# A change to a kernel

A Trainium2 kernel in raw Bass. Each change is traced through the code before it is run; then its result is given, and at the end why.

## The inputs

From the reference program:

~~~python
kernel_name = 'mk_adj_preln_d2_adj_r2_2c888b'
_drawn_inputs = setup_inputs
def setup_inputs(seed: int=0):
    np.random.seed(seed)
    _w = jnp.asarray
    def _rec_inputs():
        import jax
        import jax.numpy as jnp
        _gk = jax.random.key(seed)
        x = -0.001003 + 1 * jax.random.normal(jax.random.fold_in(_gk, 1), (6144, 128), jnp.float32)
        _a = jax.random.bernoulli(jax.random.fold_in(_gk, 2), 0.000325521, (6144, 6144))
        adj = _a.astype(jnp.int32)
        return (x, adj)
    x, adj = _rec_inputs()
    def _L0_gnn_setup():
        import jax, jax.numpy as jnp
        import numpy as np
        M = 6144
        N = 6144
        D = 128
        TEMPERATURE = 0.07
        NEG_PAD = jnp.float32(-2 ** 32 + 1)
        key = jax.random.key(seed)
        k1, k2, k3, k4 = jax.random.split(key, 4)
        xx_anchor = jax.random.normal(k1, (M, D), dtype=jnp.float32)
        inp = jax.random.normal(k2, (N, D), dtype=jnp.float32)
        adj = (jax.random.uniform(k3, (M, N)) < 0.002).astype(jnp.int32)
        limit = jnp.sqrt(6.0 / (D + D)).astype(jnp.float32)
        weight = jax.random.uniform(k4, (D, D), minval=-limit, maxval=limit, dtype=jnp.float32)
        return {'xx_anchor': xx_anchor, 'input': inp, 'adj': adj, 'weight': weight}
    _L0_gnn_all = _L0_gnn_setup()
    _L0_gnn_in = {k: v for k, v in _L0_gnn_all.items() if k in ('input', 'weight')}
    del _L0_gnn_all
    def _L1_gnn_setup():
        import jax, jax.numpy as jnp
        import numpy as np
        N = 4096
        IN = 128
        OUT = 128
        THR = 0.0001
        ALPHA = 0.2
        NEG = -1000000000.0
        key = jax.random.key(seed)
        k1, k2, k3, k4 = jax.random.split(key, 4)
        inp = jax.random.normal(k1, (N, IN), jnp.float32)
        W = jax.random.normal(k2, (IN, OUT), jnp.float32) * (1.414 * np.sqrt(2.0 / (IN + OUT)))
        a = jax.random.normal(k3, (2 * OUT, 1), jnp.float32) * (1.414 * np.sqrt(2.0 / (2 * OUT + 1)))
        adj = jax.random.randint(k4, (N, N), 0, 2, jnp.int32)
        return {'input': inp, 'W': W, 'a': a, 'adj': adj, 'M': N}
    _L1_gnn_all = _L1_gnn_setup()
    _L1_gnn_in = {k: v for k, v in _L1_gnn_all.items() if k in ('W', 'a')}
    del _L1_gnn_all
    return {'x': x, 'adj': adj, 'L0_gnn_input': _L0_gnn_in['input'], 'L0_gnn_weight': _L0_gnn_in['weight'], 'L1_gnn_W': _L1_gnn_in['W'], 'L1_gnn_a': _L1_gnn_in['a']}
def setup_inputs(seed=0):
    import zlib
    import numpy as np
    out = dict(_drawn_inputs(seed))
    spreads = {}
    factors = {}
    for name, (base, spread) in spreads.items():
        noise = np.random.default_rng([zlib.crc32(name.encode()), seed]).standard_normal(out[name].shape)
        drawn = base * np.exp(spread * noise) if base else spread * noise
        out[name] = jnp.asarray(drawn.astype(out[name].dtype))
    for name, factor in factors.items():
        out[name] = (out[name] * factor).astype(out[name].dtype)
    return out
~~~

## The kernel

This version passes the check below. Parts that the changes do not touch are left out, as marked.

~~~python
import concourse.bass as bass
from concourse import mybir
import itertools
from contextlib import ExitStack
F32 = mybir.dt.float32
BF16 = mybir.dt.bfloat16
I32 = mybir.dt.int32
U32 = mybir.dt.uint32
U8 = mybir.dt.uint8
F8 = mybir.dt.float8e4
ALU = mybir.AluOpType
ACT = mybir.ActivationFunctionType
AX = mybir.AxisListType.X
P = 128
EPS = 1e-5
TEMPERATURE = 0.07
# ... lines 17 to 44 left out
def dense_path(nc, x, adj, inp, w0, w1, a, out):
    N, D = x.shape
    T = N // P
    C = 512
    NC = N // C
    Q = C // P
# ... lines 51 to 54 left out
    with ExitStack() as ctx:
        def sb(name, shape, dt=F32):
            return ctx.enter_context(nc.sbuf_tensor("d_" + name, shape, dt))
        def sem(name):
            return ctx.enter_context(nc.semaphore("d_" + name))
        x_all = sb("x_all", [P, T, D])
# ... lines 61 to 71 left out
        ident = sb("ident", [P, P])
        zero_c = sb("zero_c", [P, 1])
# ... lines 74 to 79 left out
        hid = sb("hid", [P, D])
        hid_t = sb("hid_t", [P, P])
        proj_t = sb("proj_t", [P, P])
        src_all = sb("src_all", [P, T])
# ... lines 84 to 100 left out
        loaded, chain = sem("loaded"), sem("chain")
        ident_z, ident_r, ones_r = sem("ident_z"), sem("ident_r"), sem("ones_r")
        bcast_r = sem("bcast_r")
        with nc.Block() as block:
            @block.sync
            def _(sp):
                sp.dma_start(x_all[:], x_v).then_inc(loaded, 16)
                sp.dma_start(values[:], inp_v).then_inc(loaded, 16)
                sp.dma_start(w_sb[:, 0, :], w0).then_inc(loaded, 16)
                sp.dma_start(w_sb[:, 1, :], w1).then_inc(loaded, 16)
                sp.dma_start(a_sb[:], a_v, allow_slow_non_contiguous=True).then_inc(loaded, 16)
                sp.wait_ge(loaded, 80)
            @block.gpsimd
            def _(pool):
                pool.memset(ident[:], 0.0).then_inc(ident_z, 1)
# ... lines 116 to 118 left out
                pool.affine_select(out=ident[:], in_=ident[:], compare_op=ALU.not_equal, fill=1.0, base=0,
                                   pattern=[[-1, P]], channel_multiplier=1).then_inc(ident_r, 1)
# ... lines 121 to 138 left out
        with nc.Block() as block:
            key_loaded, key_turned, key_kept = sem("key_loaded"), sem("key_turned"), sem("key_kept")
            @block.sync
            def _(sp):
                sp.sem_inc(key_turned, 1)
                with sp.Fori(0, T) as t:
                    sp.wait_ge(key_turned, t + 1)
                    sp.dma_start(key_in[:], inp_v[:, t, :]).then_inc(key_loaded, 16)
            @block.tensor
            def _(pe):
                pe.wait_ge(ident_r, 1)
                pe.sem_inc(key_kept, 1)
                with pe.Fori(0, T) as t:
                    pe.wait_ge(key_loaded, t * 16 + 16)
                    pe.wait_ge(key_kept, t + 1)
                    nc.tensor.transpose(tp_ps[0][:, 0:P], key_in[:], ident[:]).then_inc(key_turned, 1)
            @block.scalar
            def _(act):
                with act.Fori(0, T) as t:
                    act.wait_ge(key_turned, t + 2)
                    nc.scalar.copy(keys_t[:, bass.ds(t * P, P)], tp_ps[0][:, 0:P]).then_inc(key_kept, 1)
        def attention(layer):
# ... lines 161 to 169 left out
            z_r, e_r, row_done = lsem("z_r"), lsem("e_r"), lsem("row_done")
            with nc.Block() as block:
                @block.sync
                def _(sp):
                    sp.sem_inc(adj_used, 1)
                    with sp.Fori(0, T) as t:
                        sp.wait_ge(adj_used, t + 1)
                        sp.dma_start(adj_sb[:], adj[bass.ds(t * P, P), :]).then_inc(adj_loaded, 16)
# ... lines 178 to 187 left out
                def _(dve):
                    link = Chain(dve, chain)
                    with dve.Fori(0, T) as t:
# ... lines 191 to 222 left out
                        nc.vector.tensor_scalar(scores[:], scores[:], row_max[:], None,
                                                ALU.subtract).then_inc(centred, 1)
# ... lines 225 to 238 left out
                        else:
                            link(nc.vector.scalar_tensor_tensor(z[:], out_ps[:, 0:D], factor[:], values[:, t, :],
                                                                ALU.mult, ALU.add))
                            nc.vector.tensor_scalar(zneg[:], z[:], 0.0, None, ALU.min).then_inc(z_r, 1)
                            link(nc.vector.tensor_scalar(z[:], z[:], 0.0, -1.0, ALU.max, ALU.add))
                            dve.wait_ge(e_r, t + 1)
# ... lines 245 to 249 left out
                def _(act):
                    with act.Fori(0, T) as t:
                        if layer == 0:
                            act.wait_ge(hid_turned, t + 1)
                            nc.scalar.copy(hid_t[:], sm_ps[:, 0:P]).then_inc(hid_kept, 1)
                            act.wait_ge(proj_r, t + 1)
                            nc.scalar.copy(proj_t[:], sm_ps[:, P:2 * P]).then_inc(proj_kept, 1)
                        act.wait_ge(centred, t + 1)
                        nc.scalar.activation(scores[:], scores[:], ACT.Exp, bias=zero_c[:],
                                             scale=1.0 if layer else 1.0 / TEMPERATURE,
                                             accum_out=row_sum[:]).then_inc(exp_r, 1)
                        for c in range(NC):
                            act.wait_ge(turned, t * NC + (c + 1))
                            nc.scalar.copy(p_t[:, c % 2, :], tp_ps[c % 2][:]).then_inc(turned_kept, 1)
                        if layer:
                            act.wait_ge(z_r, t + 1)
                            nc.scalar.activation(zneg[:], zneg[:], ACT.Exp, bias=zero_c[:], scale=1.0).then_inc(e_r, 1)
                @block.tensor
                def _(pe):
# ... lines 269 to 275 left out
                    with pe.Fori(0, T) as t:
                        if layer == 0:
                            pe.wait_ge(hid_r, t + 1)
                            nc.tensor.transpose(sm_ps[:, 0:P], hid[:], ident[:]).then_inc(hid_turned, 1)
# ... lines 280 to 311 left out
        with nc.Block() as block:
            @block.vector
            def _(dve):
                link = Chain(dve, chain)
                with dve.Fori(0, T) as t:
                    layer_norm_relu(link, x_all[:, t, :]).then_inc(hid_r, 1)
# ... lines 318 to 323 left out
            def _(pe):
                pe.wait_ge(bcast_r, 1)
                pe.sem_inc(valid_kept, 1)
                with pe.Fori(0, T) as t:
                    pe.wait_ge(hid_r, t + 1)
                    nc.tensor.transpose(tp_ps[0][:, 0:P], hid[:], ident[:]).then_inc(hid_turned, 1)
# ... lines 330 to 340 left out
            def _(act):
                with act.Fori(0, T) as t:
                    act.wait_ge(hid_turned, t + 1)
                    nc.scalar.copy(hid_t[:], tp_ps[0][:, 0:P]).then_inc(hid_kept, 1)
                    act.wait_ge(both_r, t + 1)
                    nc.scalar.copy(values[:, t, :], tp_ps[1][:, 0:P]).then_inc(both_kept, 1)
                    nc.scalar.copy(proj_t[:], tp_ps[1][:, P:2 * P]).then_inc(both_kept, 1)
                    act.wait_ge(parts_r, t + 1)
                    nc.scalar.copy(keys_t[:, bass.ds(t * P, P)], sm_ps[:, 0:P]).then_inc(parts_kept, 1)
                    nc.scalar.copy(src_all[:, bass.ds(t, 1)], sm_ps[:, 2 * P:2 * P + 1]).then_inc(parts_kept, 1)
# ... lines 351 to 353 left out
        with nc.Block() as block:
            @block.sync
            def _(sp):
                sp.dma_start(out_v, x_all[:]).then_inc(stored, 16)
                sp.wait_ge(stored, 16)
def fast_path(nc, x, adj, inp, w0, w1, a, out, overflow):
    N, D = x.shape
    T = N // P
    B = 4
# ... lines 363 to 366 left out
    FOLD = 512
    BLOCKS = N // FOLD
    G = 3
# ... lines 370 to 375 left out
    SLOTS = 16
    BG = B * G
    LW = 2 * SLOTS + 1
    LP = LW + 1
    REC = D + 3
# ... lines 381 to 384 left out
    PIECES = 3
    RW = PIECES * SLOTS
    GAP = 512.0
    Q = 8
# ... lines 389 to 403 left out
    with ctx:
        def sb(name, shape, dt=F32):
            return ctx.enter_context(nc.sbuf_tensor(name, shape, dt))
# ... lines 407 to 410 left out
        x_all = sb("x_all", [P, T, D])
# ... lines 412 to 417 left out
        E = [E0[:]] + [arena[:, i * T * REC:(i + 1) * T * REC].rearrange("p (t c) -> p t c", c=REC) for i in range(2)]
# ... lines 419 to 424 left out
        src_all = sb("src_all", [P, T])
        pen_all = sb("pen_all", [P, T, SLOTS], BF16)
# ... lines 427 to 442 left out
        over_end = sb("over_end", [P, BG])
        over = sb("over", [P, 4])
        over1 = sb("over1", [P, 1])
        below = sb("below", [P, BG, P], BF16)
        pick = sb("pick", [P, BG, 2, SLOTS])
        idx_f = sb("idx_f", [P, BG])
        spare_row = sb("spare_row", [P, B, G])
        no_edge = sb("no_edge", [P, BG])
        X = sb("X", [P, 2, BG, D])
        no_row = sb("no_row", [P, B, P])
        g_r = sb("g_r", [P, B, D])
        g3 = sb("g3", [P, PIECES, B, D], BF16)
        hx = sb("hx", [P, B, D])
        hx_t = sb("hx_t", [P, B, P])
        hid = sb("hid", [P, B, D])
        hid_t = sb("hid_t", [P, B, P])
        RTp = sb("RTp", [P, BG, P])
        s_e = sb("s_e", [P, 2, BG])
        s_w = sb("s_w", [P, BG])
        s3 = sb("s3", [P, BG, PIECES], BF16)
        pick3 = sb("pick3", [P, BG, PIECES, SLOTS], BF16)
        sc = sb("sc", [P, B, SLOTS])
        ex = sb("ex", [P, B, SLOTS])
        mi = sb("mi", [P, B, 2])
        mi_w = sb("mi_w", [P, B, 2])
        mi3 = sb("mi3", [P, B, PIECES, 2], BF16)
        mie = sb("mie", [P, BG, 2])
        d_e = sb("d_e", [P, BG])
        x_e = sb("x_e", [P, BG])
# ... lines 472 to 483 left out
        shift_x = sb("shift_x", [P, T])
        hs = sb("hs", [P, 2, B, REC])
        hs_b = hs[:].rearrange("p q b c -> p (q b c)").bitcast(BF16).rearrange("p (q b c) -> p q b c", q=2, b=B)
        cap = sb("cap", [P, B])
# ... lines 488 to 493 stand in the diff
        tri_le = sb("tri_le", [P, P], BF16)
        bits = sb("bits", [P, BLOCKS, P], BF16)
        key_one = sb("key_one", [P, P], BF16)
        key_add = sb("key_add", [P, FOLD], BF16)
        iota_b = sb("iota_b", [P, P], BF16)
        slot_of = sb("slot_of", [P, BG, SLOTS], BF16)
        half_c = sb("half_c", [P, 1])
        zero_c = sb("zero_c", [P, 1])
# ... lines 502 to 506 left out
        K = [bank("K0"), bank("K1")]
# ... lines 508 to 516 left out
        key_const, pool_const, pool_chain, chain = sem("key_const"), sem("pool_const"), sem("pool_chain"), sem("chain")
        below_r, R_made, RT_made, lists3_r = sem("below_r"), sem("R_made"), sem("RT_made"), sem("lists3_r")
        act_chain = sem("act_chain")
# ... lines 520 to 530 left out
        hid_r, hid_turned, hid_kept, h_r, h_kept, rec_r = (sem(s) for s in (
            "hid_r", "hid_turned", "hid_kept", "h_r", "h_kept", "rec_r"))
        table_stored = [sem("table_stored0"), sem("table_stored1")]
        hx_r, hx_turned, hx_kept, g_made, g_high, g3_r = (sem(s) for s in (
            "hx_r", "hx_turned", "hx_kept", "g_made", "g_high", "g3_r"))
# ... lines 536 to 544 stand in the diff
            return bass.ds(FROM[b] * G, SIZES[b] * G)
        def wait(eng, s, value):
            if value > 0:
                eng.wait_ge(s, value)
        def x_of(b):
# ... lines 550 to 552 left out
        p_e = SB[:, 288:288 + BG]
# ... lines 554 to 557 left out
        def cols(bank_, b):
            return bank_[:, 0:SIZES[b] * D].rearrange("p (b m) -> p b m", m=D)
        def quads(bank_):
            return bank_[:].rearrange("p (b m) -> p b m", b=B)
        X_flat = X[:].rearrange("p q e d -> p (q e d)")
# ... lines 563 to 570 stand in the diff
        cand_w = cand[:].rearrange("p b l e -> p (b l e)")
        above_w = above[:].rearrange("p g b s -> p (g b s)")
        sm = code_f[:, 112:112 + B]
        sc2, vm2, ex2 = (cand_w[:, i * Q * SLOTS:(i + 1) * Q * SLOTS].rearrange("p (t s) -> p t s", s=SLOTS)
                         for i in range(3))
        pk, pk_w = (above_w[:, i * Q * 3:(i + 1) * Q * 3].rearrange("p (t k) -> p t k", k=3) for i in range(2))
        pk3 = above_w[:, 48:48 + Q * PK // 2].bitcast(BF16).rearrange("p (t k) -> p t k", k=PK)
# ... lines 578 to 580 left out
        nval, sm2 = code_f[:, 80:80 + Q], code_f[:, 96:96 + Q]
        RPARTS = [sum((SIZES[k] * G + 3) // 4 for k in range(b)) for b in range(NB + 1)]
        def parts_of(b):
            return RPARTS[b + 1] - RPARTS[b]
        S2 = [W0, W1]
        S3 = [SA, SB]
        att2 = [K[0], K[1], G0, G1]
        def halves(j):
            return [b for b in range(NB) if FROM[b] // B == j]
        def rows4(j):
            return bass.ds(j * B, B)
        def rows8(i):
            return bass.ds(i * Q, Q)
        def edges8(i):
            return bass.ds(i * QG, QG)
        with nc.Block() as block:
            @block.sync
            def _(sp):
                def store(b):
                    sp.wait_ge(rec_r, b + 1)
                    sp.dma_start(table_of(b), hs[:, b % 2, 0:SIZES[b], :]).then_inc(table_stored[b % 2], 16)
                for n in range(NB):
                    for u in range(SIZES[n]):
                        for third in range(G):
                            load = (FROM[n] + u) * G + third
                            wait(sp, signed, load - RING + 1)
                            sp.dma_start(ring[:, load % RING, :],
                                         rows_of(adj, n)[:, u, third * THIRD:(third + 1) * THIRD]
                                         ).then_inc(adj_loaded[load % RING], 16)
                            if load == RING - 1:
                                sp.dma_start(w_sb[:, 0, :], w0).then_inc(w_loaded, 16)
                                sp.dma_start(w_sb[:, 1, :], w1).then_inc(w_loaded, 16)
                                sp.dma_start(a_sb[:, 0:2], a_v, allow_slow_non_contiguous=True).then_inc(w_loaded, 16)
                                full = (NB - 2) * B
                                sp.dma_start(x_all[:, 0:full, :].rearrange("p (b j) d -> p b j d", j=B),
                                             x[0:full * P, :].rearrange("(b p j) d -> p b j d", p=P, j=B)
                                             ).then_inc(x_loaded, 16)
                                for b in (NB - 2, NB - 1):
                                    sp.dma_start(x_all[:, tiles(b), :], rows_of(x, b)).then_inc(x_loaded, 16)
                            if load == 2 * RING - 1:
                                sp.dma_start(inp_sb, inp_v).then_inc(inp_loaded, 16)
# ... lines 622 to 625 left out
                for q in range(2):
                    sp.wait_ge(table_stored[q], 16 * len(range(q, NB, 2)))
                def own(j):
                    for b in halves(j):
                        at = FROM[b] - j * B
                        sp.dma_start(hs[:, j % 2, at:at + SIZES[b], :], table_of(b)).then_inc(h2_r[j % 2], 16)
                own(0)
# ... lines 633 to 639 stand in the diff
                        sp.dma_start(rows_of(out, b), x_all[:, tiles(b), :]).then_inc(out_stored, 16)
                sp.wait_ge(out_stored, 16 * NB)
            @block.gpsimd
            def _(pool):
                link = Chain(pool, pool_chain)
# ... lines 645 to 648 left out
                for b in range(BLOCKS):
                    last = pool.affine_select(out=bits[:, b, :], in_=bits[:, b, :], compare_op=ALU.not_equal,
                                       fill=float(FOLD // 2 << b), base=0, pattern=[[-1, P]], channel_multiplier=1)
# ... lines 652 to 655 left out
                pool.iota(key_add[32:33, :], pattern=[[1, FOLD]], base=-(FOLD // 2), channel_multiplier=0,
                          allow_small_or_imprecise_dtypes=True).then_inc(key_const, 1)
                pool.wait_ge(key_const, 1)
                pool.memset(ident[:], 0.0)
                pool.memset(tri_lt[:], 1.0)
                pool.memset(tri_le[:], 1.0)
                pool.memset(ones[:], 1.0)
                pool.memset(a_sb[:, 2:3], 1.0)
# ... lines 664 to 671 stand in the diff
                pool.affine_select(out=step_of[:], in_=step_of[:], compare_op=ALU.not_equal, fill=-1.0, base=1,
                                   pattern=[[-1, P]], channel_multiplier=1)
                pool.affine_select(out=tri_lt[:], in_=tri_lt[:], compare_op=ALU.is_gt, fill=0.0, base=0,
                                   pattern=[[1, P]], channel_multiplier=-1)
                pool.affine_select(out=tri_le[:], in_=tri_le[:], compare_op=ALU.is_ge, fill=0.0, base=0,
                                   pattern=[[1, P]], channel_multiplier=-1)
                pool.iota(iota_b[:], pattern=[[1, P]], base=0, channel_multiplier=0,
                          allow_small_or_imprecise_dtypes=True)
                pool.iota(spare_row[:], pattern=[[1, B], [THIRD, G]], base=1, channel_multiplier=15,
                          allow_small_or_imprecise_dtypes=True)
                pool.iota(slot_of[:], pattern=[[0, BG], [-1, SLOTS]], base=0, channel_multiplier=1,
# ... lines 683 to 685 left out
                def neighbours(b, first, last):
                    pool.wait_ge(idx_r, b + 1)
                    if b < NB - 1:
                        wait(pool, att_r, b - 1)
# ... lines 690 to 695 left out
                def records(g, first, last):
                    for t in range(first, last):
                        pool.indirect_dma_start(
                            out=E[g][:, t, :], out_offset=None, in_=tables[g],
                            in_offset=bass.IndirectOffsetOnAxis(ap=idx_near[:, t, g:g + 1], axis=0)
                        ).then_inc(E_r[g][t // Q], 16)
# ... lines 702 to 705 left out
                for n in range(1, NB):
                    neighbours(n - 1, 0, BG)
# ... lines 708 to 727 left out
            def _(act):
                link = Chain(act, act_chain)
                act.wait_ge(key_const, 1)
                def convert(n, c):
                    load = FROM[n] * G + c
                    act.wait_ge(adj_loaded[load % RING], (load // RING + 1) * 16)
                    wait(act, folded, load - RING + 1)
                    nc.scalar.activation(sign[:, load % RING, :], ring[:, load % RING, :], ACT.Sign, bias=half_c[:],
                                         scale=1.0, saturate=False).then_inc(signed, 1)
                def hidden_x(b):
                    act.wait_ge(ln_x_r, (FROM[b] + SIZES[b] - 1) // PART + 1)
                    wait(act, hx_turned, b)
                    for t in range(SIZES[b]):
                        tile = FROM[b] + t
                        last = nc.scalar.activation(hx[:, t, :], x_all[:, tile, :], ACT.Relu,
                                                    bias=shift_x[:, tile:tile + 1], scale=rstd_x[:, tile:tile + 1])
                    last.then_inc(hx_r, 1)
                def keep_turned_x(b):
                    act.wait_ge(hx_turned, b + 1)
                    wait(act, g_made, b)
                    nc.scalar.copy(hx_t[:, 0:SIZES[b]], cols(W0, b)).then_inc(hx_kept, 1)
                def keep_high(b):
                    act.wait_ge(g_made, b + 1)
                    wait(act, spread_r, FROM[b])
                    nc.scalar.copy(g3[:, 0, 0:SIZES[b]], cols(W0, b)).then_inc(g_high, 1)
# ... lines 753 to 766 left out
                def keep_h(b):
                    act.wait_ge(h_r, b + 1)
                    wait(act, table_stored[b % 2], 16 * (b // 2))
                    nc.scalar.copy(hs[:, b % 2, 0:SIZES[b], 0:D], cols(W1, b)).then_inc(h_kept, 1)
                def exponent(b):
                    act.wait_ge(centred, b + 1)
                    nc.scalar.activation(ex[:, 0:SIZES[b]], sc[:, 0:SIZES[b]], ACT.Exp, bias=zero_c[:],
                                         scale=1.0 / TEMPERATURE).then_inc(ex_r, 1)
                def exponent_of_edges(b):
                    act.wait_ge(d_r, b + 1)
                    nc.scalar.activation(x_e[:, 0:SIZES[b] * G], d_e[:, 0:SIZES[b] * G], ACT.Exp, bias=zero_c[:],
                                         scale=1.0 / TEMPERATURE).then_inc(exp_e_r, 1)
                def hidden(b):
                    act.wait_ge(ln_r, b + 1)
                    wait(act, hid_turned, b)
                    for t in range(SIZES[b]):
                        last = nc.scalar.activation(hid[:, t, :], x_all[:, FROM[b] + t, :], ACT.Relu,
                                                    bias=shift[:, t:t + 1], scale=rstd[:, t:t + 1])
                    last.then_inc(hid_r, 1)
                def keep_turned(b):
                    act.wait_ge(hid_turned, b + 1)
                    wait(act, h_r, b)
                    nc.scalar.copy(hid_t[:, 0:SIZES[b]], cols(W1, b)).then_inc(hid_kept, 1)
                for n in range(NB + 5):
# ... lines 791 to 820 left out
                    if n == 0:
                        act.wait_ge(wt_r, 1)
                        nc.scalar.copy(w1_t[:], W0[:, 0:P]).then_inc(wt_kept, 1)
                        act.wait_ge(ws_r, 1)
                        nc.scalar.copy(w1_s[:], W0[:, P:P + 3]).then_inc(ws_kept, 1)
                    if n == 1:
# ... lines 827 to 834 stand in the diff
                    nc.scalar.activation(ex2, sc2, ACT.Exp, bias=zero_c[:], scale=1.0).then_inc(ex2_r, 1)
                def exponent2_of_edges(i):
                    act.wait_ge(d2_r, i + 1)
                    nc.scalar.activation(x2_e, u_e.rearrange("p t g -> p (t g)"), ACT.Exp, bias=zero_c[:],
                                         scale=1.0).then_inc(exp2_e_r, 1)
# ... lines 840 to 849 left out
            def _(dve):
# ... lines 851 to 856 left out
                tt, ts, stt = nc.vector.tensor_tensor, nc.vector.tensor_scalar, nc.vector.scalar_tensor_tensor
                copy = nc.vector.tensor_copy
# ... lines 859 to 866 left out
                def decode(b):
# ... lines 868 to 871 left out
                    copy(code_f[:, 0:w], kk)
# ... lines 873 to 875 left out
                    link(ts(col_f[:, 0:w], col_i[:, 0:w], float(1 - (BIAS_E + KEY_BITS) * FOLD), None, ALU.add))
                    for level in range(LEVELS):
                        ts(exp_i[:, 0:w], code_f[:, 0:w].bitcast(I32), 23, None, ALU.logical_shift_right)
                        link(ts(top_i[:, 0:w], code_f[:, 0:w].bitcast(I32), 0x7F800000, None, ALU.bitwise_and))
                        stt(cand[:, 0:size, level, :], exp_i[:, 0:w].rearrange("p (b e) -> p b e", b=size), float(FOLD),
# ... lines 881 to 910 left out
                def ends_of_rows(b):
# ... lines 912 to 914 left out
                    tt(below[:, 0:n_e], iota_b[:].unsqueeze(1).broadcast_to([P, n_e, P]),
                       SA[:, BG:BG + n_e].unsqueeze(2).broadcast_to([P, n_e, P]), ALU.is_lt).then_inc(below_r, 1)
                    tt(lists3[:, q, 0:size, :, 2 * SLOTS].rearrange("p b g -> p g b"),
                       SA[:, 0:n_e].rearrange("p (b g) -> p g b", g=G), cum[:, 1:G + 1, 0:size], ALU.subtract)
                    tt(over_end[:, 0:n_e], over_end[:, 0:n_e], SA[:, BG:BG + n_e], ALU.max).then_inc(lists3_r, 1)
                def columns_of_edges(b):
# ... lines 921 to 926 left out
                    tt(pick[:, 0:n_e], ohs_all[:, edges(b), :].unsqueeze(2).broadcast_to([P, n_e, 2, SLOTS]),
                       led[:, :, 0:2 * SLOTS].rearrange("p e (c s) -> p e c s", c=2), ALU.mult).then_inc(lists_kept, 1)
# ... lines 929 to 938 left out
                def record(b):
# ... lines 940 to 951 left out
                    tt(pieces[:, :, 2 * D + 2], dst_w[:, 0:size], pieces[:, :, 2 * D + 1], ALU.subtract).then_inc(rec_r, 1)
# ... lines 953 to 963 left out
                def pieces_of_scores(b):
                    n_e = SIZES[b] * G
                    s, parts = s_e[:, b % 2, 0:n_e], s3[:, 0:n_e]
# ... lines 967 to 971 left out
                    tt(pick3[:, 0:n_e], ohs_all[:, edges(b), :].unsqueeze(2).broadcast_to([P, n_e, PIECES, SLOTS]),
                       parts.unsqueeze(3).broadcast_to([P, n_e, PIECES, SLOTS]), ALU.mult).then_inc(so_r, 1)
                def split_g(b):
# ... lines 975 to 978 left out
                    tt(g3[:, 2, 0:size], g_r[:, 0:size], g3[:, 1, 0:size], ALU.subtract).then_inc(g3_r, 1)
                def centre(b):
# ... lines 981 to 986 left out
                    tt(score_, score_, mi[:, 0:size, 0:1].broadcast_to([P, size, SLOTS]), ALU.subtract).then_inc(centred, 1)
                def normalise(b):
                    size = SIZES[b]
                    parts = mi3[:, 0:size]
# ... lines 991 to 996 left out
                    tt(parts[:, :, 2, :], mi_w[:, 0:size], parts[:, :, 1, :], ALU.subtract).then_inc(p_r, 1)
                def differences(b):
# ... lines 999 to 1003 left out
                    tt(d_e[:, 0:n_e], s_e[:, b % 2, 0:n_e], mie[:, 0:n_e, 0], ALU.subtract).then_inc(d_r, 1)
                def shares(b):
# ... lines 1006 to 1008 left out
                    wait(dve, att_r, b)
# ... lines 1010 to 1017 left out
                def norms_of_x(k):
# ... lines 1019 to 1028 left out
                    stt(shift_x[:, part], mv_x[:, :, 0], -1.0, rstd_x[:, part], ALU.mult, ALU.mult).then_inc(ln_x_r, 1)
                def rows_without_edges(b):
                    wait(dve, att_r, b)
# ... lines 1032 to 1044 left out
                def norms(b):
                    ts(var[:], mv[:, :, 1], EPS, None, ALU.add)
                    link(ts(half_var[:], mv[:, :, 1], EPS, -0.5, ALU.add, ALU.mult))
                    wait(dve, hid_r, b)
                    rsqrt_of(rstd[:], var[:], half_var[:], newton[:])
                    stt(shift[:], mv[:, :, 0], -1.0, rstd[:], ALU.mult, ALU.mult).then_inc(ln_r, 1)
# ... lines 1051 to 1105 left out
                link(nc.vector.reduce_max(over[:, 3:4], over_end[:], AX))
                ts(over[:, 0:1], over[:, 0:1], float(FOLD), None, ALU.is_ge)
                ts(over[:, 1:2], over[:, 1:2], float(FOLD), None, ALU.is_ge)
                ts(over[:, 2:3], over[:, 2:3], 0.0, None, ALU.is_gt)
                link(ts(over[:, 3:4], over[:, 3:4], float(P), None, ALU.is_gt))
# ... lines 1111 to 1116 stand in the diff
                        pieces = E[g][:, rows8(i), D:D + 2].bitcast(BF16)[:, :, 0:PIECES]
                        last = tt(sel[i % 2][:, :, g], ohs_all[:, edges8(i), :].rearrange("p (t g) s -> p t g s", g=G)[:, :, g, :]
                                  .unsqueeze(2).broadcast_to([P, Q, PIECES, SLOTS]),
                                  pieces.unsqueeze(3).broadcast_to([P, Q, PIECES, SLOTS]), ALU.mult)
                    last.then_inc(take_r, 1)
                    dve.wait_ge(take_r, i + 1)
# ... lines 1123 to 1131 stand in the diff
                    tt(sc2, sc2, pk[:, :, 1:2].broadcast_to([P, Q, SLOTS]), ALU.subtract).then_inc(cen2, 1)
                    nc.vector.reduce_sum(nval, vm2, AX)
                def norm2(i):
                    dve.wait_ge(ex2_r, i + 1)
                    link(nc.vector.reduce_sum(sm2, ex2, AX))
                    link(nc.vector.reciprocal(pk[:, :, 2], sm2))
                    pieces = pk3[:, :, 0:3 * PIECES].rearrange("p t (c k) -> p t c k", k=3)
                    stt(pk3[:, :, PK - 1], pk[:, :, 2], THR, nval, ALU.is_gt, ALU.mult)
                    link(copy(pieces[:, :, 0, :], pk))
                    link(tt(pk_w, pk, pieces[:, :, 0, :], ALU.subtract))
                    link(copy(pieces[:, :, 1, :], pk_w))
                    tt(pieces[:, :, 2, :], pk_w, pieces[:, :, 1, :], ALU.subtract).then_inc(pk_r, 1)
                def spread_shares(i):
                    return S3[i % 2][:, 0:QG * PK].rearrange("p (e k) -> p e k", k=PK)
                def differences2(i):
                    dve.wait_ge(shares2_r, i + 1)
                    link(nc.vector.reduce_sum(
                        m3, spread_shares(i)[:, :, 0:3 * PIECES].rearrange("p e (c k) -> p e k c", k=3), AX))
                    m = m3.rearrange("p (t g) k -> p t g k", g=G)
                    for g in range(G):
                        last = tt(u_e[:, :, g], E[g][:, rows8(i), D + 2], m[:, :, g, 0], ALU.add)
                    link(last)
                    link(stt(u_e, u_e, ALPHA, u_e, ALU.mult, ALU.max))
                    link(tt(u_e, u_e, m[:, :, :, 1], ALU.subtract))
                    ts(u_e, u_e, 0.0, None, ALU.min).then_inc(d2_r, 1)
                def weights2(i):
                    dve.wait_ge(exp2_e_r, i + 1)
                    link(tt(w_e, x2_e, m3[:, :, 2], ALU.mult))
                    link(stt(w_e, w_e, THR, w_e, ALU.is_ge, ALU.mult))
                    link(tt(shares_of(i), w_e, spread_shares(i)[:, :, PK - 1], ALU.mult))
                def shares2(j):
                    wait(dve, att2_r, j - 1)
# ... lines 1164 to 1178 stand in the diff
                        take(i)
# ... lines 1180 to 1200 stand in the diff
            def _(pe):
                mm, tr = nc.tensor.matmul, nc.tensor.transpose
                pe.wait_ge(key_const, 1)
                def fold(n, c):
                    tile, third = FROM[n] + c // G, c % G
                    load = tile * G + third
                    if third == 0:
                        wait(pe, keys_used, tile - 1)
                    pe.wait_ge(signed, load + 1)
                    bank_ = K[tile % 2]
                    if third == 0:
                        mm(bank_[:], key_one[:], key_add[:], start=True, stop=False)
                    for j in range(TB):
                        last = mm(bank_[:], bits[:, third * TB + j, :], sign[:, load % RING, j * FOLD:(j + 1) * FOLD],
                                  start=False, stop=(third == G - 1 and j == TB - 1))
                    last.then_inc(folded, 1)
                def spread(b, t):
# ... lines 1218 to 1220 left out
                    wait(pe, spread_used, FROM[b] + t // 3)
                    for g in range(G):
                        for c in range(PIECES):
                            last = mm(spread_bank(t)[:, g * P:(g + 1) * P], R_all[:, (FROM[b] + t) * G + g, :],
                                      g3[:, c, t, :], start=(c == 0), stop=(c == PIECES - 1))
                    last.then_inc(spread_r, 1)
                def first_edges(b):
                    pe.wait_ge(deg_r, b + 1)
                    wait(pe, lists_kept, b)
                    wait(pe, rec_r, b - 2)
                    n_e = SIZES[b] * G
                    rhs = deg[:, 0:SIZES[b]].rearrange("p b g -> p (b g)")
                    mm(SA[:, 0:n_e], tri_lt[:], rhs, start=True, stop=True)
                    mm(SA[:, BG:BG + n_e], tri_le[:], rhs, start=True, stop=True).then_inc(pref_r, 1)
                def make_R(b):
                    pe.wait_ge(below_r, b + 1)
                    wait(pe, spread_used, FROM[b])
                    for i in range(0, SIZES[b] * G, 4):
# ... lines 1239 to 1241 left out
                        mm(one_hot_bank(i // 4)[:, 0:width * P], step_of[:],
# ... lines 1243 to 1282 left out
                def attend(b):
                    pe.wait_ge(no_row_r, b + 1)
                    pe.wait_ge(RTp_r, b + 1)
                    if att_of(b) is W1:
                        wait(pe, h_kept, b)
# ... lines 1288 to 1294 left out
                def turn_hx(b):
                    pe.wait_ge(hx_r, b + 1)
                    wait(pe, g3_r, b)
                    wait(pe, spread_used, FROM[b])
# ... lines 1299 to 1306 left out
                def turn_hid(b):
                    pe.wait_ge(hid_r, b + 1)
                    wait(pe, h_kept, b)
# ... lines 1310 to 1312 left out
                def project_hid(b):
                    pe.wait_ge(hid_kept, b + 1)
                    pe.wait_ge(lists_kept, min(b + 3, NB))
                    wait(pe, rec_r, b)
# ... lines 1317 to 1320 left out
                for n in range(NB + 5):
# ... lines 1322 to 1361 left out
                    if n == 0:
                        pe.wait_ge(pool_const, 1)
                        pe.wait_ge(w_loaded, 48)
                        tr(W0[:, 0:P], w_sb[:, 1, :], ident[:]).then_inc(wt_r, 1)
                        pe.wait_ge(wt_kept, 1)
                        mm(W0[:, P:P + 3], w1_t[:], a_sb[:], start=True, stop=True).then_inc(ws_r, 1)
                        pe.wait_ge(ws_kept, 1)
                    if n == 1:
                        pe.wait_ge(inp_summed, 1)
                        mm(W1[:, 0:D], ones[:], inp_sum[:], start=True, stop=True).then_inc(mean_r, 1)
# ... lines 1372 to 1383 stand in the diff
                    for t in range(Q):
                        for g in range(G):
                            e = t * G + g
                            last = mm(S3[i % 2][:, e * PK:(e + 1) * PK], R_all[:, i * QG + e, :], pk3[:, t, :],
                                      start=True, stop=True)
# ... lines 1389 to 1399 stand in the diff
                        edge_shares2(i - 1)
                    if 0 <= i - 2:
                        attend2(2 * (i - 2) + 1)
                    if i < NQ:
# ... lines 1404 to 1414 left out
def kernel(**inputs):
# ... lines 1416 to 1426 left out
    result = run_bass_kernel_spmd(nc, [arrays], core_ids=[0])
    return result.results[0]["out_x"]
~~~

## The check

Each version is built for the chip and then run in the instruction-level simulator with its race detector on. The run must end, and the outputs must be finite and agree with the reference within bounds. A version can fail by a data race, a semaphore race, a deadlock, NaN or inf, wrong values, a read of memory that it has not written, or a refusal by the build. The simulator fills memory that was never written with NaN and refuses most reads of bytes that still belong to an earlier tile.

## Change 1, to the kernel above

~~~diff
--- before.py
+++ after.py
@@ -488,6 +488,9 @@
         dst_w = sb("dst_w", [P, B])
         ident = sb("ident", [P, P])
         step_of = sb("step_of", [P, P], BF16)
+        ident_b = sb("ident_b", [P, P], BF16)
+        src3 = sb("src3", [P, T, PIECES], BF16)
+        src_w = sb("src_w", [P, T])
         ones = sb("ones", [P, P])
         inp_sum = sb("inp_sum", [P, D])
         tri_lt = sb("tri_lt", [P, P], BF16)
@@ -536,9 +539,9 @@
         over_r, over_sum = sem("over_r"), sem("over_sum")
         E_r = [[sem(f"E{g}_r{i}") for i in range(NQ)] for g in range(G)]
         h2_r = [sem("h2_r0"), sem("h2_r1")]
-        take_r, rows2_r, cen2, ex2_r, pk_r, shares2_r, d2_r, exp2_e_r, RTp2_r, att2_r, z_r, e_r, out_r, out_stored = (
+        take_r, rows2_r, cen2, ex2_r, pk_r, shares2_r, d2_r, exp2_e_r, RTp2_r, att2_r, src_r, e_r, out_r, out_stored = (
             sem(s) for s in ("take_r", "rows2_r", "cen2", "ex2_r", "pk_r", "shares2_r", "d2_r", "exp2_e_r", "RTp2_r",
-                             "att2_r", "z_r", "e_r", "out_r", "out_stored"))
+                             "att2_r", "src_r", "e_r", "out_r", "out_stored"))
         def tiles(b):
             return bass.ds(FROM[b], SIZES[b])
         def edges(b):
@@ -563,8 +566,7 @@
         def late(start):
             return X_flat[:, start:start + B * D].rearrange("p (b d) -> p b d", d=D)
         RTp2 = [RTp[:], X_flat[:, 0:BG * P].rearrange("p (e r) -> p e r", r=P)]
-        z = [late(BG * P), late(BG * P + B * D)]
-        zr = [late(BG * P + 2 * B * D), hid[:]]
+        zr = [late(BG * P), hid[:]]
         h2 = [hs[:, q, :, 0:D] for q in range(2)]
         sel = [b[:, 0:QG * RW].rearrange("p (t g c s) -> p t g c s", t=Q, g=G, c=PIECES) for b in (
             g3[:].rearrange("p c b d -> p (c b d)"), below[:].rearrange("p e r -> p (e r)"))]
@@ -633,7 +635,7 @@
                 own(1)
                 for j in range(T // B):
                     if j + 2 < T // B:
-                        sp.wait_ge(z_r, j + 1)
+                        sp.wait_ge(att2_r, j + 1)
                         own(j + 2)
                     sp.wait_ge(out_r, j + 1)
                     for b in halves(j):
@@ -664,8 +666,11 @@
                 pool.memset(cum[:, G, :], 0.0)
                 pool.memset(hs[:], 0.0)
                 pool.memset(step_of[:], 0.0)
+                pool.memset(ident_b[:], 0.0)
                 link(pool.memset(zero_c[:], 0.0))
                 pool.affine_select(out=ident[:], in_=ident[:], compare_op=ALU.not_equal, fill=1.0, base=0,
+                                   pattern=[[-1, P]], channel_multiplier=1)
+                pool.affine_select(out=ident_b[:], in_=ident_b[:], compare_op=ALU.not_equal, fill=1.0, base=0,
                                    pattern=[[-1, P]], channel_multiplier=1)
                 link(pool.affine_select(out=step_of[:], in_=step_of[:], compare_op=ALU.not_equal, fill=1.0, base=0,
                                         pattern=[[-1, P]], channel_multiplier=1))
@@ -827,8 +832,8 @@
                         act.wait_ge(mean_r, 1)
                         nc.scalar.mul(mean_b[:], W1[:, 0:D], 1.0 / N).then_inc(mean_kept, 1)
                 def elu_parts(j):
-                    act.wait_ge(z_r, j + 1)
-                    link(nc.scalar.activation(zr[j % 2], z[j % 2], ACT.Relu, bias=zero_c[:], scale=-1.0))
+                    act.wait_ge(att2_r, j + 1)
+                    link(nc.scalar.activation(zr[j % 2], quads(att2[j % 4]), ACT.Relu, bias=zero_c[:], scale=-1.0))
                     nc.scalar.activation(zr[j % 2], zr[j % 2], ACT.Exp, bias=zero_c[:], scale=-1.0).then_inc(e_r, 1)
                 def exponent2(i):
                     act.wait_ge(cen2, i + 1)
@@ -1111,6 +1116,11 @@
                 nc.vector.reduce_sum(over1[:], over[:], AX).then_inc(over_r, 1)
                 dve.wait_ge(over_sum, 1)
                 copy(overflow[0:1, 0:1], SB[0:1, 511:512])
+                def pieces_of_own():
+                    link(copy(src3[:, :, 0], src_all[:]))
+                    link(tt(src_w[:], src_all[:], src3[:, :, 0], ALU.subtract))
+                    link(copy(src3[:, :, 1], src_w[:]))
+                    tt(src3[:, :, 2], src_w[:], src3[:, :, 1], ALU.subtract).then_inc(src_r, 1)
                 def take(i):
                     for g in range(G):
                         dve.wait_ge(E_r[g][i], Q * 16)
@@ -1123,9 +1133,7 @@
                 def centre2(i):
                     dve.wait_ge(rows2_r, i + 1)
                     link(nc.vector.reduce_sum(sc2, S2[i % 2][:, 0:Q * RW].rearrange("p (t c s) -> p t s c", t=Q, c=PIECES), AX))
-                    link(tt(sc2, sc2, src_all[:, rows8(i)].unsqueeze(2).broadcast_to([P, Q, SLOTS]), ALU.add))
                     link(stt(sc2, sc2, ALPHA, sc2, ALU.mult, ALU.max))
-                    link(tt(sc2, sc2, pen_all[:, rows8(i), :], ALU.add))
                     copy(pk[:, :, 0], src_all[:, rows8(i)])
                     ts(vm2, sc2, -0.1 * FAR, None, ALU.is_gt)
                     link(nc.vector.reduce_max(pk[:, :, 1], sc2, AX))
@@ -1164,15 +1172,12 @@
                     e = bass.ds(j * BG, BG)
                     w = shares_of(j // 2)[:, (j % 2) * BG:(j % 2 + 1) * BG]
                     tt(RTp2[j % 2], RT_all[:, e, :], w.unsqueeze(2).broadcast_to([P, BG, P]), ALU.mult).then_inc(RTp2_r, 1)
-                def add_own(j):
+                def result(j):
                     dve.wait_ge(att2_r, j + 1)
-                    dve.wait_ge(h2_r[j % 2], 16 * sum(len(halves(k)) for k in range(j % 2, j + 1, 2)))
-                    tt(z[j % 2], quads(att2[j % 4]), h2[j % 2], ALU.add).then_inc(z_r, 1)
-                def result(j):
-                    dve.wait_ge(z_r, j + 1)
-                    link(stt(x_all[:, rows4(j), :], z[j % 2], 0.0, x_all[:, rows4(j), :], ALU.max, ALU.add))
+                    link(stt(x_all[:, rows4(j), :], quads(att2[j % 4]), 0.0, x_all[:, rows4(j), :], ALU.max, ALU.add))
                     dve.wait_ge(e_r, j + 1)
                     stt(x_all[:, rows4(j), :], zr[j % 2], -1.0, x_all[:, rows4(j), :], ALU.add, ALU.add).then_inc(out_r, 1)
+                pieces_of_own()
                 for i in range(NQ + 2):
                     e1, e2 = 0 <= i - 1 < NQ, 0 <= i - 2
                     if i < NQ:
@@ -1180,21 +1185,18 @@
                     if e1:
                         differences2(i - 1)
                     if e2:
-                        add_own(2 * (i - 2))
+                        result(2 * (i - 2))
                     if i < NQ:
                         centre2(i)
                     if e1:
                         weights2(i - 1)
                         shares2(2 * (i - 1))
                     if e2:
-                        add_own(2 * (i - 2) + 1)
-                        result(2 * (i - 2))
+                        result(2 * (i - 2) + 1)
                     if i < NQ:
                         norm2(i)
                     if e1:
                         shares2(2 * (i - 1) + 1)
-                    if e2:
-                        result(2 * (i - 2) + 1)
                 link.step()
                 link.reset()
             @block.tensor
@@ -1372,12 +1374,18 @@
                 pe.wait_ge(over_r, 1)
                 mm(SB[0:1, 511:512], over1[:], ones[:, 0:1], start=True, stop=True).then_inc(over_sum, 1)
                 def rows2(i):
+                    pe.wait_ge(src_r, 1)
+                    wait(pe, cen2, i - 1)
+                    parts = S2[i % 2][:, 0:Q * RW].rearrange("p (t c s) -> p t c s", t=Q, c=PIECES)
+                    mm(parts, ident_b[:], src3[:, rows8(i), :].unsqueeze(3).broadcast_to([P, Q, PIECES, SLOTS]),
+                       start=True, stop=False)
+                    mm(parts[:, :, 0, :], ident_b[:], pen_all[:, rows8(i), :], start=False, stop=False)
                     pe.wait_ge(take_r, i + 1)
-                    wait(pe, cen2, i - 1)
                     for t in range(Q):
                         for g in range(G):
                             last = mm(S2[i % 2][:, t * RW:(t + 1) * RW], RT_all[:, (i * Q + t) * G + g, :],
-                                      sel[i % 2][:, t, g].rearrange("p c s -> p (c s)"), start=(g == 0), stop=(g == G - 1))
+                                      sel[i % 2][:, t, g].rearrange("p c s -> p (c s)"), start=False,
+                                      stop=(t == Q - 1 and g == G - 1))
                     last.then_inc(rows2_r, 1)
                 def edge_shares2(i):
                     pe.wait_ge(pk_r, i + 1)
@@ -1389,11 +1397,13 @@
                     last.then_inc(shares2_r, 1)
                 def attend2(j):
                     pe.wait_ge(RTp2_r, j + 1)
-                    wait(pe, z_r, j - 3)
+                    wait(pe, out_r, j - 3)
+                    pe.wait_ge(h2_r[j % 2], 16 * sum(len(halves(k)) for k in range(j % 2, j + 1, 2)))
                     for t in range(B):
+                        mm(att2[j % 4][:, t * D:(t + 1) * D], ident[:], h2[j % 2][:, t, :], start=True, stop=False)
                         for g in range(G):
                             last = mm(att2[j % 4][:, t * D:(t + 1) * D], RTp2[j % 2][:, t * G + g, :],
-                                      E[g][:, j * B + t, 0:D], start=(g == 0), stop=(g == G - 1))
+                                      E[g][:, j * B + t, 0:D], start=False, stop=(g == G - 1))
                     last.then_inc(att2_r, 1)
                 for i in range(NQ + 2):
                     if 0 <= i - 1 < NQ:
~~~

### Trace

1. Hunks in order.
 - Buffers: `ident_b` (256 B), `src3` (48·3·2 = 288 B) and `src_w` (192 B) are added per partition.
 - Semaphores: `z_r` leaves and `src_r` enters, so the count is unchanged.
 - `z` disappears, and `zr[0]` moves to `late(BG * P)`.
 - SP: the gate before `own(j + 2)` changes from `z_r` to `att2_r`.
 - Pool: a memset and an `affine_select` are added for `ident_b`.
 - ACT: `elu_parts` waits on `att2_r` and reads the PSUM bank `att2[j % 4]`.
 - DVE: `pieces_of_own` is added, `centre2` loses two adds, `add_own` goes, `result` reads PSUM, and the loop is reordered.
 - PE `rows2`: two identity matmuls seed `S2`, with new start/stop flags.
 - PE `attend2`: an identity matmul adds `h2`, with new waits on `out_r` and `h2_r`.

2. Who writes `ident_b` before PE reads it? `pool.memset(ident_b[:], 0.0)` precedes `link(pool.memset(zero_c[:], 0.0))`, and the select follows that link, exactly where `ident` gets its own. PE runs `pe.wait_ge(pool_const, 1)` at n = 0, long before `rows2`. The increment of `pool_const` is in left-out lines; the same wait covers `ident`, whose select sits just before.

3. `src3`: each of the first three instructions of `pieces_of_own` is linked, and the last increments `src_r`. PE runs `pe.wait_ge(src_r, 1)` before the first use. All 48 tiles and three pieces are written. Three bf16 pieces carry about 24 bits, so the sum matches the fp32 source. The writer of `src_all` is left out; this read comes after all of phase one on DVE.

4. Operands of the seed matmul. The output `parts` covers 8·48 = 384 fp32 columns of one bank, under 512. The moving operand has steps 3, 1, 0 over 8, 3, 16, so three free dims, which fits the 4-D layout; both operands are bf16. The second writes `parts[:, :, 0, :]`, steps 48 and 1 over 8 and 16, with a matching [8, 16] block of `pen_all`.

5. Flags in `rows2`. The first matmul has `start=True`, which clears the whole bank's bits and sets 384 columns. Everything after has `start=False`, so pen and the 24 edge matmuls add. There is one start in the bank per i, so no partial sum is cut off. The Trainium skill's PSUM page says that `first_mm` clears bits for the whole 2 KiB bank; here it comes only first.

6. Is `S2` free when the seed is written? i = 0 and 1 use W0 and W1 after `src_r`, which DVE signals after phase one and `over_sum`; formerly `take_r` came from that same point of DVE's stream or later. For i = 2, `wait(pe, cen2, 1)` shows that `centre2(0)` has consumed W0. For i = 5, cen2 ≥ 4 covers `centre2(3)`. This closes.

7. Arithmetic of `centre2`. Pen is now added before the leaky step. A masked slot becomes about 0.2·(src − FAR) instead of leaky(src) − FAR. The test `-0.1 * FAR` still separates −0.2·FAR from valid scores, where pen would be 0. With FAR large against the scores (its value is left out), the exponent underflows to 0. A row with no edge has 16 equal slots, a sum of 16, and `nval` 0, all finite. ALPHA is 0.2 in the source model. This closes subject to FAR's value.

8. `attend2`. For each t the identity matmul starts the 128-column range, and three edge matmuls add. The next t's start clears bits of finished columns only; data stays. `ident` and `h2` are both fp32, `h2[j % 2][:, t, :]` is [128, 128]. z = h2 + attention results as before.

9. Loading and reuse of `h2`. `h2_r` is awaited on PE with the old formula. `own(j + 2)` writes hs half j % 2 after `att2_r` ≥ j + 1, when `attend2(j)` has read it. For j = 0, 1 the first loads precede the loop. No later load on the same semaphore can be issued before the wait for j is met, so the count is unambiguous.

10. Reuse of `att2[j % 4]`: `wait(pe, out_r, j - 3)`. For j = 4 that is out_r ≥ 1, so `result(0)` is done, and `result(0)` had awaited `e_r` ≥ 1, so ACT's read is done too. For j = 11, out_r ≥ 8 covers `result(7)`. Both readers are covered.

11. `zr` reuse: ACT writes `zr[j % 2]` after `att2_r` ≥ j + 1; must `result(j - 2)` have read it? `attend2(j)` needs `RTp2_r` ≥ j + 1 from `shares2(j)`. In DVE trip i, `result(2(i-2))` precedes `shares2(2(i-1))`, and `result(2(i-2)+1)` precedes `shares2(2(i-1)+1)`. So `result(j - 2)` always precedes `shares2(j)`; VectorE is a strict FIFO, per the Trainium skill. It closes. Space: `late(1536)` ends at 2048 of 3072, beside `RTp2[1]` at 0:1536, no overlap.

12. Deadlock? `result(2(i-2))` now waits for `e_r` before `centre2(i)`. ACT must therefore run `elu_parts(2(i-2))` before `exponent2(i)`, which awaits `cen2` from `centre2(i)`. ACT's loop order is in left-out lines and the diff does not change it. If both elu calls followed `exponent2(i)`, this would hang; the printed lines do not show that. The odd result needs its elu before `norm2(i)`, and `exponent2(i)` can run by then because `centre2(i)` precedes.

13. The SP side: `own(j)` is issued after out_r ≥ j − 2 and att2_r ≥ j − 1. For j = 3: `result(0)` and `attend2(1)`; `attend2(3)` waits for it. `result(0)` is DVE trip 2, `shares2(3)` also trip 2 and later. No cycle. For j = 5, `result(2)` is in trip 3 ahead of `shares2(5)`'s end of that trip. At the last j there is no `own`, only stores.

14. Two readers of one bank: ACT's Relu and DVE's `stt` both start on `att2_r` ≥ j + 1 and read the same bank, columns and partitions, with nothing between. The Trainium skill's PSUM page states that ScalarE read against VectorE read in one bank and quadrant raises a collision on the chip. As bytes it is read against read, so no value can change in a memory-race sense; whether the simulator's detector counts such a pair is not shown. The `stt` has one PSUM input, which is legal.

15. Weighing. Waits, flags, masks and buffer reuse close. Riskiest access is the paired read of `att2[j % 4]`: against writes it is closed by `wait(pe, out_r, j - 3)`, but between ACT and DVE no line orders it. Next comes the unseen ACT order. The forecast is a pass, with a bank conflict as the leading alternative and a hang behind it.

Verdict before the run: it passes the check (chance of passing: 62 in 100).

### Result

The version failed with a data race.

~~~text
PsumBankConflict: PSUM bank conflict (core 0): Activation READ(K0) and the earlier DVE READ(K0) both use PSUM bank 0, partitions 0-31, and nothing orders them: the earlier instruction is DVE instruction #1820 and engine Activation is only synchronized with DVE instructions through #1819.
Prior Instruction I-5308 : DVE TensorScalarPtr wait:S[att2_r]>=1 out=[dt.float32@x_all_set:[[6144, 128], [1, 512]]] in=[dt.float32@K0_set:[[512, 128], [1, 512]], 0, dt.float32@x_all_set:[[6144, 128], [1, 512]]] op0=AluOpType.max reverse0=False op1=AluOpType.add reverse1=False apply_transpose=False is_tensor_scalar_addr=False is_scalar_tensor_tensor=True is_tensor_tensor_scan=False negate_second_output=False  update:S[chain]++1
Current Instruction I-2320 : ACT Activation wait:S[att2_r]>=1 out=[dt.float32@X_set+1536:[[3072, 128], [1, 512]]] in=[dt.float32@K0_set:[[512, 128], [1, 512]], dt.float32@zero_c_set:[[1, 128], [1, 1]], -1, 0] func=ActivationFunctionType.Relu  update:S[act_chain]++1
~~~

## Trying a fix

Step 14 found it: both readers of K0 start on `att2_r` ≥ 1, the DVE `stt` (instruction #1820) and the ACT Relu, which is synchronized only through #1819. The repair must order the two reads; `e_r`, which follows the linked Relu, already supplies that for every j.

~~~diff
--- before.py
+++ after.py
@@ -1175,6 +1175,6 @@
                 def result(j):
                     dve.wait_ge(att2_r, j + 1)
+                    dve.wait_ge(e_r, j + 1)
                     link(stt(x_all[:, rows4(j), :], quads(att2[j % 4]), 0.0, x_all[:, rows4(j), :], ALU.max, ALU.add))
-                    dve.wait_ge(e_r, j + 1)
                     stt(x_all[:, rows4(j), :], zr[j % 2], -1.0, x_all[:, rows4(j), :], ALU.add, ALU.add).then_inc(out_r, 1)
                 pieces_of_own()
~~~

DVE now reads each bank after ACT's Relu and Exp, and `out_r` still frees it for PE. No count or space changes. The wait only moves within `result`, so no new cycle arises. The message also eases step 12: Relu for j = 0 ran while `centre2(2)` stood behind the wait for `e_r`, so `elu_parts(0)` precedes `exponent2(2)`. A hidden fault in values, or an early seed of W0 or W1, remains the main risk. Chance of passing: 84 in 100.

The patched version passed the check.

The run confirms that waiting for `e_r` before the first `stt` orders both reads of every `att2` bank, and that no second fault hid behind the first; the patched version was not run on a chip. The patch cures the fault but orders more than needed: VectorE's PSUM read needs only the Relu, and now cannot overlap the Exp either. Nothing else of the change is given up.

## Why change 1 failed

By the Trainium skill's PSUM page, two engines on one bank and quadrant at the same time collide, reads included: a ScalarE read against a VectorE read raised `PSUM_COLLISION` on 20 of 20 executes, with mostly wrong data. This kernel was not run on a chip, but an overlap there would do harm. Before the change `add_own` alone read the bank, and `z_r` released both later readers to SBUF.

The trace in hindsight. Step 14 went wrong. It found the exact pair, "with nothing between", and cited the page's collision rule. It then set the pair aside because "whether the simulator's detector counts such a pair is not shown". The check's list of outcomes does not name a PSUM bank conflict, but the result files it as a data race. The page says that colliding reads mostly return wrong data, so the step's "no value can change" was no reason to set the pair aside, and the pair should have decided the forecast. Step 10 counted both readers against the next PE write only.

Step 11 closed the reuse of `zr` on VectorE's order. The reuse is a write after a read, and the patched version passed with it unchanged.

Step 12's possible hang is answered for j = 0 by the message of the failing run. ScalarE reached the Relu of j = 0, while `centre2(2)` stood behind `result(0)`, so `elu_parts(0)` comes before `exponent2(2)`. Later trips of the failing version were not run; the patched version, with the same loop orders, ended its run.

To carry over. When a change replaces an SBUF copy by direct PSUM reads on ScalarE and VectorE, check that a semaphore orders those two readers against each other in each bank and quadrant. A shared wait on the TensorE producer does not do that, and two reads that overlap in time collide too.
